# A change to a kernel

A Trainium2 kernel in raw Bass for eight cores. Each change is traced through the code before it is run; then its result is given, and at the end why.

## The inputs

The reference program's inputs, by name, type and shape, before any split over the cores:

~~~text
L0_attn_hidden_states: float32 [8, 2048, 1024]
L0_attn_Wq: float32 [256, 1024]
L0_attn_Wk: float32 [256, 1024]
L0_attn_Wv: float32 [1024, 1024]
L0_attn_Wo: float32 [1024, 1024]
L0_attn_g_weight: float32 [64]
L0_ffn_W1: float32 [4096, 1024]
L0_ffn_b1: float32 [4096]
L0_ffn_W2: float32 [1024, 4096]
L0_ffn_b2: float32 [1024]
~~~

## The kernel

This version passes the check below.

~~~python
import contextlib
import math
import numpy as np
import concourse.bass as bass
import concourse.mybir as mybir
from concourse.bass_utils import run_bass_kernel_spmd
F32 = mybir.dt.float32
BF16 = mybir.dt.bfloat16
AF = mybir.ActivationFunctionType
ALU = mybir.AluOpType
AX = mybir.AxisListType.X
T = 2048
D = 1024
E = 64
FF = 4096
NT = 16
KD = 8
NI = 32
NJ = 32
SC = 1.0 / math.sqrt(32.0)
BI = 4.0 / math.sqrt(32.0)
KB = 1024
SBUF_BASE = 16512
EMPTIED_BY = {"q": "D", "k": "D", "qk": "D", "qg": "A", "qv": "A", "s": "A",
              "vk": "A", "v": "A", "kx": "A", "q2": "A", "vv": "A", "v1": "A", "t": "A",
              "wo": "D", "th": "D"}
TH_SLOT = 26
TH2_J = 20
def ln_tiles(i):
    if i == 0:
        return (5,)
    if i == 1:
        return (6, 7)
    return (i + 6,) if i <= 9 else ()
def turned_first(i):
    return (i + 4,) if i in (1, 2) else (i + 5,) if 3 <= i <= 10 else ()
def turned_late(i):
    return {0: (4,), 2: (7,)}.get(i, ())
def own_unit(n):
    if 16 <= n < 28:
        return ("kx", n)
    return ("v", n) if n % 16 == 15 else ("vk", n)
def side_unit(i):
    B, ph = i // 4, i % 4
    if i < 16:
        base = 16 + 4 * (B - 1)
        if ph == 2:
            return ("qk", B + 1)
        if ph == 3:
            return ("qv" if B else "qg", B + 1)
        if B:
            return (("vv", base), ("v1", base + 2))[ph]
    elif B < 7 and ph in (1, 2):
        return (("qk", "qg")[ph - 1], B + 1)
    return None
def side_value(B):
    return 16 + 4 * (B - 2) + 3
def value_unit(n):
    if not 16 <= n < 28:
        return own_unit(n)
    m, r = divmod(n - 16, 4)
    return (("vv", n), ("vv", n - 1), ("v1", n), ("qv", m + 2))[r]
def square_unit(B):
    return ("qv" if 2 <= B <= 4 else "qg", B)
N_FIRST = 18
N_SETUP = 27
def unit_table():
    order = [("q", 0), ("k", 0), ("qg", 0)]
    for i in range(NI):
        order += [("s", i)]
        if i == 0:
            order += [("vk", 0)]
        order += [("t", t) for t in turned_first(i)]
        if i + 1 < NI:
            order += [own_unit(i + 1)]
            if (i + 1) % 16:
                order += [("q2", i + 1)]
        order += [("t", t) for t in turned_late(i)]
        if i >= 19:
            order += [("wo", i - 3)]
        if side_unit(i) is not None:
            order += [side_unit(i)]
        if i == TH_SLOT:
            order += [("th", 0)]
    return order + [("wo", 29), ("wo", 30), ("wo", 31)]
UNITS = unit_table()
UID = {u: n for n, u in enumerate(UNITS)}
A_DONE = []
D_DONE = []
for _kind, _n in UNITS:
    A_DONE.append((A_DONE[-1] if A_DONE else 0) + (EMPTIED_BY[_kind] == "A"))
    D_DONE.append((D_DONE[-1] if D_DONE else 0) + (EMPTIED_BY[_kind] == "D"))
PAIR_NO = [(n - UID[("s", 31)]) % 2 for n in range(len(UNITS))]
assert PAIR_NO[UID[("wo", 28)]] == 1
PAIR_NO[UID[("wo", 29)]] = 1
PAIR_NO[UID[("wo", 30)]] = 0
PAIR_NO[UID[("wo", 31)]] = 2
LAST_ON_PAIR = [max([m for m in range(n) if PAIR_NO[m] == PAIR_NO[n]], default=None)
                for n in range(len(UNITS))]
LOADS = [("a1", n) for n in range(16)] + [("t1", n) for n in range(13)]
LOADS += [("t2", 0), ("t1", 13), ("t2", 1), ("t1", 14), ("t2", 2), ("t1", 15)]
LOADS += [("t2", n) for n in range(3, 16)]
LID = {x: n for n, x in enumerate(LOADS)}
STG = [n % 2 for n in range(len(LOADS))]
STG[LID[("t2", 14)]] = 1
STG[LID[("t2", 15)]] = 1
ORD = [STG[:n + 1].count(STG[n]) for n in range(len(LOADS))]
Q_BEFORE = {("a1", 2): 3, ("a1", 6): 4, ("a1", 9): 5, ("a1", 13): 6, ("t1", 1): 7}
T_PE = 4
A1_DVE = list(range(10, 16))
A1_ACT = list(range(16, 26))
def updates(i):
    return i + 1 if i < 15 else i
def pair_of(g):
    if g < 4:
        return ("SS", "ST", "ST", "W")[g]
    return ("SS", "ST", "W", "Y")[g % 4]
def build_program():
    nc = bass.Bass("TRN2", target_bir_lowering=False)
    x_d = nc.dram_tensor("x", [T, D], F32, kind="ExternalInput").ap()
    wqk_d = nc.dram_tensor("wqk", [2, 128, KD, 256], F32, kind="ExternalInput").ap()
    wv_d = nc.dram_tensor("wv", [2, KD, 128, 512], F32, kind="ExternalInput").ap()
    wo_d = nc.dram_tensor("wo", [KD, 2, 128, 512], F32, kind="ExternalInput").ap()
    g_d = nc.dram_tensor("g128", [128, 1], F32, kind="ExternalInput").ap()
    w1_d = nc.dram_tensor("w1r", [16, 4, 128, 512], F32, kind="ExternalInput").ap()
    b1_d = nc.dram_tensor("b1r", [128, 32], F32, kind="ExternalInput").ap()
    w2_d = nc.dram_tensor("w2r", [16, 4, 128, 512], F32, kind="ExternalInput").ap()
    b2_d = nc.dram_tensor("b2r", [1, D], F32, kind="ExternalInput").ap()
    out_d = nc.dram_tensor("out", [T, D], F32, kind="ExternalOutput").ap()
    res_scr = nc.dram_tensor("res_scr", [T, D], F32, kind="Internal").ap()
    def at(name, shape, dt, off_kb):
        return nc.alloc_sbuf_tensor_at(name, shape, dt,
                                       offset=SBUF_BASE + int(off_kb * KB))
    xnT = at("xnT", [128, NT, KD, 128], BF16, 0)
    stg = at("stg", [128, 2, 2048], F32, 32)
    consts = at("consts", [128, 384], F32, 204)
    b2bc = at("b2bc", [128, D], BF16, 205.5)
    w1t = at("w1t", [128, 6, KD, 128], BF16, 48)
    hT = at("hT", [128, NJ, T], BF16, 76)
    w2t = ([at(f"w2t{u}", [128, 4, 512], BF16, 60 + 4 * u) for u in range(4)]
           + [at("w2t4", [128, 4, 512], BF16, 52),
              at("w2t5", [128, 4, 512], BF16, 56),
              at("w2t6", [128, 4, 512], BF16, 48)]
           + [at(f"w2t{7 + u}", [128, 4, 512], BF16, 4 * u) for u in range(7)]
           + [at("w2t14", [128, 4, 512], BF16, 64)]
           + [at("w2t15", [128, 4, 512], BF16, 60)])
    stg2 = at("stg2", [128, 2, 2048], F32, 188)
    xs = at("xs", [128, 2, 512], F32, 28)
    res = at("res", [128, 2, 512], F32, 32)
    osb = at("osb", [128, 2, 512], F32, 36)
    rst = at("rst", [128, 2, D], F32, 68)
    wqk = at("wqk_sb", [128, 2, KD, 256], BF16, 76)
    wv = at("wv_sb", [128, 2, KD, 512], BF16, 84)
    xr = at("xr", [128, 4, D], F32, 60)
    xn_tm = at("xn_tm", [128, 2, D], BF16, 200)
    ident = at("ident", [128, 128], BF16, 196.25)
    hio = at("hio", [128, 8], F32, 48.25)
    htmp = at("htmp", [128, 8], F32, 48.5)
    hmask = at("hmask", [128, 8], F32, 48.75)
    wo = at("wo_sb", [128, KD, D], BF16, 100)
    yT = at("yT", [128, NT, KD, 128], BF16, 116)
    qblk = at("qblk", [128, 2, 8, 512], BF16, 148)
    qkT = at("qkT", [128, 2, 2, 512], BF16, 164)
    vk = at("vk", [128, 2, 1024], BF16, 168)
    v2 = at("v2", [128, 12, 512], BF16, 48)
    kf0 = at("kf0", [128, 2, 8, 8, 16], BF16, 172)
    kf1 = at("kf1", [128, 2, 2, 128], BF16, 176)
    qf0 = at("qf0", [128, 2, 8, 128], BF16, 177)
    Am = at("Am", [128, 2, 8, 128], BF16, 181)
    qf1 = at("qf1", [128, 2, 2, 512], BF16, 185)
    st0 = at("st0", [128, 512], BF16, 189)
    st1 = at("st1", [128, 2, 256], BF16, 190)
    ysq = at("ysq", [128, 512], BF16, 191)
    ytm = at("ytm", [128, 2, 512], BF16, 192)
    L0 = at("L0", [128, 8, 8, 16], BF16, 194)
    L1 = at("L1", [128, 8, 8], BF16, 196)
    KX = at("KX", [128, 8, 64], BF16, 196.5)
    tril = at("tril", [128, 128], BF16, 197.5)
    tril05 = at("tril05", [128, 128], BF16, 197.75)
    tio = at("tio", [128, 8, 16], F32, 198)
    Ix = at("Ix", [128, 8, 25], BF16, 198.5)
    Bh = at("Bh", [128, 8], F32, 199)
    mio = at("mio", [128, 2, 4], F32, 199.25)
    mtmp = at("mtmp", [128, 4], F32, 199.5)
    m1 = at("m1", [128, 2, 4], F32, 199.75)
    C_G, C_EPS, C_BI, C_Z, C_O, C_J = 0, 1, 2, 3, 4, 12
    C_S1, C_S2, C_TH, C_T1, C_T1N, C_T2, C_T2N = 5, 6, 7, 8, 9, 10, 11
    C_A1, C_A2 = 16, 32
    C_B1 = 48
    C_ST = 80
    C_MV = 104
    C_SD = 108
    C_RC = 110
    C_SS = 112
    C_SR = 128
    C_RI = 144
    C_ONES = 256
    def cc(col, n=1):
        return consts[:, col:col + n]
    nc.const_aps.register(F32, 0.0, cc(C_Z))
    nc.const_aps.register(F32, 1.0, cc(C_O))
    pSS = nc.alloc_psum_tensor("pSS", [128, 1024], F32)
    pST = nc.alloc_psum_tensor("pST", [128, 1024], F32)
    pY = nc.alloc_psum_tensor("pY", [128, 1024], F32)
    pW = nc.alloc_psum_tensor("pW", [128, 1024], F32)
    PAIR = {"SS": pSS, "ST": pST, "Y": pY, "W": pW}
    def out_bank(n):
        t = (pSS, pSS, pST, pST, pW, pW, pY, pY)[n % 8]
        return t[:, 512 * (n % 2):512 * (n % 2) + 512]
    def bank(key, half=0):
        t = (pSS, pW, pY)[PAIR_NO[UID[key]]]
        return t[:, 512 * half:512 * half + 512]
    def banks(key):
        return (pSS, pW, pY)[PAIR_NO[UID[key]]][:]
    ctx = contextlib.ExitStack()
    def S(name):
        return ctx.enter_context(nc.semaphore(name))
    class Ring:
        def __init__(self, name, k):
            self.s = [S(f"{name}{n}") for n in range(k)]
        def inc(self, dma, i):
            dma.then_inc(self.s[i % len(self.s)], 16)
        def wait_done(self, e, i):
            e.wait_ge(self.s[i % len(self.s)], 16 * (i // len(self.s) + 1))
    dC = S("dC"); dB2 = S("dB2"); dX = Ring("dX", 4); dA2 = Ring("dA2", 2)
    dQK = [S("dQK0"), S("dQK1")]; dV0 = [S("dV0a"), S("dV0b")]; dV1 = [S("dV1a"), S("dV1b")]; dWO = S("dWO")
    dQS = S("dQS"); dQP = S("dQP"); dQR = S("dQR"); dYT = Ring("dYT", 2); dXS = Ring("dXS", 2)
    dRS = Ring("dRS", 2); dRL = Ring("dRL", 2); dO = Ring("dO", 2)
    dL = [S("dL0"), S("dL1")]
    sIO = S("sIO"); sMS = S("sMS"); sSU = S("sSU")
    sLB = S("sLB"); sLA = S("sLA"); sLS = S("sLS"); sLR = S("sLR"); sXN = S("sXN")
    pWU = S("pWU"); pYD = S("pYD"); pU = S("pU"); pH = S("pH")
    pTH = S("pTH"); pO = S("pO"); pT = S("pT")
    aT = S("aT"); aW = S("aW"); aYS = S("aYS"); aRS = S("aRS"); aS0 = S("aS0")
    sA1 = S("sA1"); sA1D = S("sA1D"); sA2 = S("sA2"); aG = S("aG")
    dQM = S("dQM"); dMK = S("dMK"); dW = S("dW"); dKF = S("dKF"); dRD = S("dRD"); dRC = S("dRC")
    dNM = S("dNM"); dS1 = S("dS1"); sTR = S("sTR"); sTH = S("sTH"); sTC = S("sTC")
    sWOG = S("sWOG"); sT1 = S("sT1"); sT2 = S("sT2"); sTA = S("sTA")
    dRB = S("dRB"); dRX = S("dRX"); dOE = S("dOE")
    def load_done(e, key):
        n = LID[key]
        e.wait_ge(dL[STG[n]], 16 * ORD[n])
    def unit_filled(e, key):
        e.wait_ge(pWU, UID[key] + 1)
    def unit_emptied(e, key):
        if EMPTIED_BY[key[0]] == "A":
            e.wait_ge(aW, A_DONE[UID[key]])
        else:
            e.wait_ge(dW, D_DONE[UID[key]])
    def bank_free(e, key):
        m = LAST_ON_PAIR[UID[key]]
        if m is not None:
            unit_emptied(e, UNITS[m])
    def q_ready(e, B):
        unit_emptied(e, ("qk" if B else "q", B))
    def k_ready(e, B):
        unit_emptied(e, ("qk" if B else "k", B))
    TURN = (pW, pSS, pST, pY)
    def turned(e, t):
        if t < T_PE:
            e.wait_ge(aT, t + 1)
        else:
            unit_emptied(e, ("t", t))
    def values(n):
        return v2[:, n - 16, :] if 16 <= n < 28 else vk[:, n % 2, 0:512]
    def q_block(e, B, heads, done):
        q_ready(e, B)
        for h in heads:
            e.dma_start(out=qblk[16 * h:16 * h + 16, B % 2, h, :],
                        in_=qkT[16 * h:16 * h + 16, B % 2, 0, :]).then_inc(done, 16)
    def sync_stream(e):
        def x_in(t):
            dX.inc(e.dma_start(out=xr[:, t % 4, :],
                               in_=x_d[t * 128:(t + 1) * 128, :]), t)
        def x_next(t):
            e.wait_ge(sXN, t + 1)
            if t == 0:
                e.wait_ge(dQK[0], 16)
            elif t <= 2:
                e.wait_ge(dV0[t - 1], 16)
            if t + 4 < NT:
                x_in(t + 4)
        for t in range(4):
            x_in(t)
        e.dma_start(out=cc(C_G), in_=g_d).then_inc(dC, 16)
        e.dma_start(out=consts[:, C_B1:C_B1 + 32], in_=b1_d).then_inc(dC, 16)
        def q_raw(B):
            q_ready(e, B)
            for g in range(2):
                e.dma_start(out=qf1[64:128, B % 2, g, :],
                            in_=qkT[64 * g:64 * g + 64, B % 2, 0, :]).then_inc(dQR, 16)
        def y_out(i):
            e.wait_ge(dNM, i + 1)
            if i >= 2:
                dYT.wait_done(e, i - 2)
            dYT.inc(e.dma_start(
                out=yT[:, i % 16, 4 * (i // 16):4 * (i // 16) + 4, :],
                in_=ytm[:, i % 2, :].rearrange("p (b i) -> p b i", b=4, i=128),
                transpose=True), i)
        def res_out(c):
            unit_emptied(e, ("wo", 16 + c))
            dRS.inc(e.dma_start(out=res_scr[c * 128:(c + 1) * 128, :],
                                in_=rst[:, c % 2, :]), c)
        for t in range(3):
            x_next(t)
        e.wait_ge(sMS, 4)
        q_raw(0)
        for t in (3, 4):
            x_next(t)
        for i in range(NI):
            if i >= 1:
                y_out(i - 1)
            for t in ln_tiles(i):
                x_next(t)
            if side_unit(i) is not None and side_unit(i)[0] == "qk":
                q_block(e, i // 4 + 1, range(4), dQS)
                q_raw(i // 4 + 1)
            if i >= 19:
                res_out(i - 19)
        y_out(31)
        dYT.wait_done(e, 31)
        for n in range(16):
            if n < 3:
                res_out(13 + n)
            if n >= 2:
                e.wait_ge(sA2, n - 1)
            dA2.inc(e.dma_start(
                out=stg2[:, n % 2, :].rearrange("p (m f) -> p m f", m=4, f=512),
                in_=w2_d[n].rearrange("m p f -> p m f")), n)
        def res_in(n):
            t, dh = (n % 16), n // 16
            if n >= 2:
                e.wait_ge(dOE, n - 1)
            dRL.inc(e.dma_start(out=res[:, n % 2, :],
                                in_=res_scr[t * 128:(t + 1) * 128,
                                            dh * 512:(dh + 1) * 512]), n)
            if n >= 2:
                e.wait_ge(dRX, n - 1)
            dXS.inc(e.dma_start(out=xs[:, n % 2, :],
                                in_=x_d[t * 128:(t + 1) * 128,
                                        dh * 512:(dh + 1) * 512]), n)
        def final_out(n):
            t, dh = (n % 16), n // 16
            e.wait_ge(dOE, n + 1)
            dO.inc(e.dma_start(out=out_d[t * 128:(t + 1) * 128,
                                         dh * 512:(dh + 1) * 512],
                               in_=osb[:, n % 2, :]), n)
        e.wait_ge(sT2, 14)
        for c in (14, 15):
            dRS.wait_done(e, c)
        e.wait_ge(pH, 2 * NJ)
        res_in(0)
        res_in(1)
        for n in range(32):
            final_out(n)
            if n + 2 < 32:
                res_in(n + 2)
        for n in (30, 31):
            dO.wait_done(e, n)
    def gp_stream(e):
        e.iota(tio[:].rearrange("p a b -> p (a b)"), [[1, 128]], base=0,
               channel_multiplier=-1,
               allow_small_or_imprecise_dtypes=True).then_inc(sIO, 1)
        e.iota(hio[:], [[-16, 8]], base=0, channel_multiplier=1,
               allow_small_or_imprecise_dtypes=True).then_inc(sIO, 1)
        e.iota(mio[:, 0, :], [[-8, 4]], base=0, channel_multiplier=1,
               allow_small_or_imprecise_dtypes=True).then_inc(sIO, 1)
        e.iota(mio[:, 1, :], [[-16, 4]], base=-64, channel_multiplier=1,
               allow_small_or_imprecise_dtypes=True).then_inc(sIO, 1)
        e.wait_ge(sSU, N_FIRST)
        e.memset(m1[:], 0.0).then_inc(sMS, 1)
        e.memset(kf1[:].rearrange("p a g t -> p (a g t)"), 1.0).then_inc(sMS, 1)
        e.memset(qf1[:].rearrange("p a g t -> p (a g t)"), 1.0).then_inc(sMS, 1)
        e.memset(qblk[:, 1, :, :].rearrange("p h t -> p (h t)").bitcast(F32),
                 0.0).then_inc(sMS, 1)
        for t in range(3):
            dX.wait_done(e, t)
        e.dma_start(out=wqk[:, 0, :, :], in_=wqk_d[0]).then_inc(dQK[0], 16)
        dX.wait_done(e, 3)
        for n in range(2):
            e.dma_start(out=wv[:, 0, 4 * n:4 * n + 4, :],
                        in_=wv_d[0, 4 * n:4 * n + 4].rearrange("k p f -> p k f")
                        ).then_inc(dV0[n], 16)
        def slot(i):
            e.wait_ge(dMK, i + 1)
        for n in range(2):
            slot(n)
            e.dma_start(out=wv[:, 1, 4 * n:4 * n + 4, :],
                        in_=wv_d[1, 4 * n:4 * n + 4].rearrange("k p f -> p k f")
                        ).then_inc(dV1[n], 16)
        q_block(e, 1, range(4, 8), dQP)
        for n, i in enumerate((3, 4, 5, 7)):
            if i == 7:
                q_block(e, 2, range(4, 8), dQP)
            slot(i)
            e.dma_start(
                out=wo[:, 2 * n:2 * n + 2, :].rearrange("p k (h f) -> p (k h) f",
                                                        h=2, f=512),
                in_=wo_d[2 * n:2 * n + 2].rearrange("k h p f -> p (k h) f")
            ).then_inc(dWO, 16)
        slot(8)
        e.dma_start(out=wqk[:, 1, :, :], in_=wqk_d[1]).then_inc(dQK[1], 16)
        e.dma_start(out=b2bc[:], in_=b2_d.broadcast_to([128, D])).then_inc(dB2, 16)
        for n, (kind, u) in enumerate(LOADS):
            if (kind, u) in Q_BEFORE:
                q_block(e, Q_BEFORE[(kind, u)], range(4, 8), dQP)
            before = [m for m in range(n) if STG[m] == STG[n]]
            if before:
                was, wu = LOADS[before[-1]]
                if was == "a1" and wu < len(A1_DVE):
                    e.wait_ge(sA1D, wu + 1)
                elif was == "a1":
                    e.wait_ge(sA1, wu + 1 - len(A1_DVE))
                else:
                    e.wait_ge({"t1": sT1, "t2": sT2}[was], wu + 1)
            src = w1_d[u] if kind in ("a1", "t1") else w2_d[u]
            e.dma_start(out=stg[:, STG[n], :].rearrange("p (m f) -> p m f", m=4, f=512),
                        in_=src.rearrange("m p f -> p m f")).then_inc(dL[STG[n]], 16)
    def vec_stream(e):
        su = [0]
        def pub(ins):
            su[0] += 1
            ins.then_inc(sSU, 1)
        def fence():
            e.wait_ge(sSU, su[0])
        def ln_a(t):
            dX.wait_done(e, t)
            s6 = C_ST + 12 * (t % 2)
            e.bn_stats(cc(s6, 6), xr[:, t % 4, 0:512]).then_inc(sLB, 1)
            e.bn_stats(cc(s6 + 6, 6), xr[:, t % 4, 512:1024]).then_inc(sLB, 1)
            e.wait_ge(sLB, 2 * t + 2)
            e.bn_aggr(cc(C_MV + 2 * (t % 2), 2), cc(s6, 12)).then_inc(sLA, 1)
        def ln_b(t):
            e.wait_ge(sLS, t + 1)
            e.reciprocal(cc(C_RC + t % 2), cc(C_SD + t % 2)).then_inc(sLR, 1)
            if t >= T_PE + 2:
                unit_filled(e, ("t", t - 2))
            elif t >= 2:
                e.wait_ge(pT, t - 1)
            e.wait_ge(sLR, t + 1)
            e.tensor_scalar(xn_tm[:, t % 2, :], xr[:, t % 4, :],
                            cc(C_MV + 2 * (t % 2)), cc(C_RC + t % 2),
                            ALU.subtract, ALU.mult).then_inc(sXN, 1)
        pub(e.memset(cc(C_EPS), 1e-5))
        pub(e.memset(cc(C_BI), BI))
        pub(e.memset(cc(C_Z), 0.0))
        pub(e.memset(cc(C_O), 1.0))
        pub(e.memset(consts[:, C_ONES:C_ONES + 128], 1.0))
        e.wait_ge(sIO, 2)
        t2 = tio[:].rearrange("p a b -> p (a b)")
        pub(e.tensor_single_scalar(ident[:], t2, 0.0, ALU.is_equal))
        pub(e.tensor_single_scalar(Ix[:, :, 0:16], tio[:], 0.0, ALU.is_equal))
        pub(e.tensor_single_scalar(Ix[:, :, 16:25], tio[:, :, 0:9], 0.0,
                                   ALU.is_equal))
        pub(e.tensor_single_scalar(htmp[:], hio[:], 0.0, ALU.is_ge))
        pub(e.tensor_single_scalar(tril[:], t2, 0.0, ALU.is_ge))
        fence()
        pub(e.scalar_tensor_tensor(hmask[:], hio[:], 15.0, htmp[:], ALU.is_le,
                                   ALU.mult))
        pub(e.tensor_reduce(Bh[:], Ix[:, :, 0:16], AX, ALU.add))
        pub(e.tensor_copy(L0[:, :, 0, :], Ix[:, :, 0:16]))
        ixw = Ix[:, :, 1:17]
        window = bass.AP(ixw.tensor, ixw.offset,
                         [list(ixw.ap[0]), [25, 8], [1, 7], [1, 16]])
        pub(e.tensor_tensor(L0[:, :, 1:8, :],
                            Ix[:, :, 0:16].unsqueeze(2).broadcast_to([128, 8, 7, 16]),
                            window, ALU.add))
        pub(e.tensor_tensor(L1[:], Ix[:, :, 0:8], Ix[:, :, 8:16], ALU.add))
        pub(e.tensor_copy(KX[:, :, 0:24], Ix[:, :, 0:24]))
        pub(e.tensor_copy(KX[:, :, 24:48], Ix[:, :, 1:25]))
        fence()
        pub(e.scalar_tensor_tensor(KX[:, :, 48:64], Ix[:, :, 0:16], 2.0,
                                   Bh[:].unsqueeze(2).broadcast_to([128, 8, 16]),
                                   ALU.mult, ALU.subtract))
        assert su[0] == N_FIRST
        ln_a(0)
        ln_a(1)
        ln_b(0)
        ln_a(2)
        ln_b(1)
        ln_a(3)
        ln_b(2)
        ln_b(3)
        e.wait_ge(sIO, 4)
        e.wait_ge(sMS, 1)
        pub(e.tensor_scalar(mtmp[0:32], mio[0:32, 0, :], 0.0, 1.0 / 32, ALU.is_ge,
                            ALU.mult))
        pub(e.tensor_scalar(mtmp[32:64], mio[32:64, 0, :], 32.0, 1.0 / 32, ALU.is_ge,
                            ALU.mult))
        pub(e.tensor_scalar(mtmp[64:128], mio[64:128, 1, :], 0.0, 0.25, ALU.is_ge,
                            ALU.mult))
        fence()
        pub(e.scalar_tensor_tensor(m1[0:32, 0, :], mio[0:32, 0, :], 7.0, mtmp[0:32],
                                   ALU.is_le, ALU.mult))
        pub(e.scalar_tensor_tensor(m1[32:64, 1, :], mio[32:64, 0, :], 39.0,
                                   mtmp[32:64], ALU.is_le, ALU.mult))
        pub(e.scalar_tensor_tensor(
            m1[64:128, :, :], mio[64:128, 1, :].unsqueeze(1).broadcast_to([64, 2, 4]),
            15.0, mtmp[64:128].unsqueeze(1).broadcast_to([64, 2, 4]), ALU.is_le,
            ALU.mult))
        pub(e.memset(m1[32:33, 0, :], 1.0))
        pub(e.memset(m1[0:1, 1, :], 1.0))
        pub(e.tensor_scalar(tril05[:], t2, 0.0, 0.5, ALU.is_ge, ALU.mult))
        assert su[0] == N_SETUP
        def empty_first(kind, half):
            unit_filled(e, (kind, 0))
            e.tensor_copy(qkT[:, 0, half, :], bank((kind, 0))).then_inc(dW, 1)
        def empty_qk(B):
            unit_filled(e, ("qk", B))
            e.tensor_copy(qkT[:, B % 2, :, :].rearrange("p a t -> p (a t)"),
                          banks(("qk", B))).then_inc(dW, 1)
        def features_k(i):
            b = i % 2
            unit_emptied(e, own_unit(i))
            kx = vk[:, b, 512:1024].rearrange("p (h f) -> p h f", h=8, f=64)
            k16 = kx[:, :, 0:16]
            p0 = list(k16.ap[0])
            e.tensor_tensor(kf0[:, b, :, 0, :], k16, kx[:, :, 48:64], ALU.mult)
            e.tensor_tensor(
                kf0[:, b, :, 2:8:2, :],
                bass.AP(k16.tensor, k16.offset, [p0, [64, 8], [0, 3], [1, 16]]),
                bass.AP(k16.tensor, k16.offset + 2, [p0, [64, 8], [2, 3], [1, 16]]),
                ALU.mult)
            e.tensor_tensor(
                kf0[:, b, :, 1:8:2, :],
                bass.AP(k16.tensor, k16.offset, [p0, [64, 8], [0, 4], [1, 16]]),
                bass.AP(k16.tensor, k16.offset + 24, [p0, [64, 8], [2, 4], [1, 16]]),
                ALU.mult)
            o1 = kf1[:, b, :, :]
            q1 = list(o1.ap[0])
            e.tensor_tensor(
                bass.AP(o1.tensor, o1.offset, [q1, [160, 2], [8, 4], [1, 8]]),
                bass.AP(k16.tensor, k16.offset, [p0, [256, 2], [64, 4], [1, 8]]),
                bass.AP(k16.tensor, k16.offset + 8, [p0, [256, 2], [64, 4], [1, 8]]),
                ALU.mult)
            e.tensor_copy(
                bass.AP(o1.tensor, o1.offset + 64, [q1, [128, 2], [16, 4], [1, 16]]),
                bass.AP(k16.tensor, k16.offset, [p0, [256, 2], [64, 4], [1, 16]])
            ).then_inc(dKF, 1)
        def rms_and_scale(i):
            b = i % 2
            e.wait_ge(aRS, i + 1)
            ri = cc(C_RI + 8 * b, 8)
            e.reciprocal(ri, cc(C_SR + 8 * b, 8)).then_inc(dRC, 1)
            if i >= 2:
                dYT.wait_done(e, i - 2)
            e.wait_ge(dRC, i + 1)
            e.tensor_tensor(
                ytm[:, b, :].rearrange("p (h f) -> p h f", h=8, f=E),
                pY[:, 512 * b:512 * b + 512].rearrange("p (h f) -> p h f", h=8, f=E),
                ri.unsqueeze(2).broadcast_to([128, 8, E]), ALU.mult).then_inc(dNM, 1)
        def empty_wo(i):
            c = i - 16
            unit_filled(e, ("wo", i))
            if c >= 2:
                dRS.wait_done(e, c - 2)
            e.tensor_copy(rst[:, c % 2, :], banks(("wo", i))).then_inc(dW, 1)
        def abs_sum(key, col):
            load_done(e, key)
            e.tensor_reduce(cc(col), stg[:, STG[LID[key]], :], AX, ALU.add,
                            apply_absolute_value=True).then_inc(sA1D, 1)
        def abs_sum2(n):
            dA2.wait_done(e, n)
            e.tensor_reduce(cc(C_A2 + n), stg2[:, n % 2, :], AX, ALU.add,
                            apply_absolute_value=True).then_inc(sA2, 1)
        def threshold(src, n, col):
            e.tensor_scalar(cc(C_TH), src, 1.0 / (FF * D), 1e-8, ALU.mult,
                            ALU.max).then_inc(sTH, 1)
            e.wait_ge(sTH, n + 1)
            e.tensor_scalar(cc(col), cc(C_TH), 0.5, None, ALU.mult).then_inc(sTC, 1)
            e.tensor_scalar(cc(col + 1), cc(C_TH), -0.5, None,
                            ALU.mult).then_inc(sTC, 1)
            e.wait_ge(sTC, 2 * n + 2)
        tern = [0]
        def ternary(dst, key, col, done, part=slice(0, 2048)):
            load_done(e, key)
            src = stg[:, STG[LID[key]], part]
            dst = dst[:, part]
            e.tensor_single_scalar(dst, src, cc(col + 1), ALU.is_lt).then_inc(sTA, 1)
            tern[0] += 1
            e.wait_ge(sTA, tern[0])
            last = e.scalar_tensor_tensor(dst, src, cc(col), dst, ALU.is_gt,
                                          ALU.subtract)
            if part.stop == 2048:
                last.then_inc(done, 1)
        def ternary1(u, part=slice(0, 2048)):
            if u >= 3:
                e.wait_ge(pH, 4 * (u - 2))
            s = (2 * u) % 6
            ternary(w1t[:, s:s + 2, :, :].rearrange("p s k f -> p (s k f)"),
                    ("t1", u), C_T1, sT1, part)
        def ternary2(u):
            if u == 0:
                for c in (14, 15):
                    dRS.wait_done(e, c)
            if u >= 4:
                e.wait_ge(pH, {4: 56, 5: 60}.get(u, 64))
            if u >= 14:
                e.wait_ge(pO, 16)
            ternary(w2t[u][:].rearrange("p j f -> p (j f)"), ("t2", u), C_T2, sT2)
        empty_first("q", 0)
        q_ready(e, 0)
        for h in range(8):
            e.tensor_scalar(qblk[:, 0, h, :], qkT[:, 0, 0, :], hmask[:, h:h + 1], None,
                            ALU.mult).then_inc(dQM, 1)
        empty_first("k", 1)
        ln_a(4)
        e.wait_ge(sMS, 2)
        for i in range(NI):
            B = i // 4
            b = i % 2
            unit_emptied(e, ("s", i))
            e.tensor_tensor(Am[:, b, :, :], Am[:, b, :, :],
                            tril[:].unsqueeze(1).broadcast_to([128, 8, 128]),
                            ALU.mult).then_inc(dMK, 1)
            if i == 0:
                ln_b(4)
                features_k(0)
            for t in ln_tiles(i)[:1]:
                ln_a(t)
            if i >= 1:
                rms_and_scale(i - 1)
            if (i + 1) % 16 < 15 and i + 1 < NI:
                features_k(i + 1)
            for t in ln_tiles(i)[:1]:
                ln_b(t)
            if i % 16 < 15:
                e.wait_ge(pU, updates(i))
                e.tensor_tensor(
                    st1[:].rearrange("p g (j f) -> p g j f", j=4, f=E),
                    pST[:, 512:1024].rearrange("p (g j f) -> p g j f", g=2, j=4, f=E),
                    m1[:].unsqueeze(3).broadcast_to([128, 2, 4, E]),
                    ALU.mult).then_inc(dS1, 1)
            if i >= 19:
                empty_wo(i - 3)
            if side_unit(i) is not None and side_unit(i)[0] == "qk":
                empty_qk(B + 1)
            if i in A1_DVE:
                n = A1_DVE.index(i)
                abs_sum(("a1", n), C_A1 + n)
            e.wait_ge(aYS, i + 1)
            e.tensor_reduce(cc(C_SS + 8 * b, 8),
                            ysq[:].rearrange("p (h f) -> p h f", h=8, f=E),
                            AX, ALU.add).then_inc(dRD, 1)
            for t in ln_tiles(i)[1:]:
                ln_a(t)
                ln_b(t)
            if i in (16, 17):
                e.wait_ge(dWO, 64)
                e.wait_ge(dC, 32)
                for k in range(4 * (i - 16), 4 * (i - 16) + 4):
                    e.tensor_scalar(wo[:, k, :], wo[:, k, :], cc(C_G), None,
                                    ALU.mult).then_inc(sWOG, 1)
            if i == TH_SLOT - 1:
                e.wait_ge(sA1, len(A1_ACT))
                e.wait_ge(sA1D, len(A1_DVE))
                e.tensor_reduce(cc(C_S1), cc(C_A1, 16), AX, ALU.add).then_inc(sTR, 1)
            if i == TH_SLOT:
                unit_filled(e, ("th", 0))
                e.tensor_copy(cc(C_S1), bank(("th", 0))[:, 0:1]).then_inc(dW, 1)
                unit_emptied(e, ("th", 0))
                threshold(cc(C_S1), 0, C_T1)
            if i in (28, 29):
                ternary1(0, slice(1024 * (i - 28), 1024 * (i - 27)))
            if i in (30, 31):
                ternary1(1, slice(1024 * (i - 30), 1024 * (i - 29)))
        rms_and_scale(31)
        for i in (29, 30, 31):
            empty_wo(i)
        ternary1(2)
        for u in range(3, 11):
            ternary1(u)
            abs_sum2(2 * (u - 3))
            abs_sum2(2 * (u - 3) + 1)
        ternary1(11)
        e.wait_ge(sA2, 16)
        e.tensor_reduce(cc(C_S2), cc(C_A2, 16), AX, ALU.add).then_inc(sTR, 1)
        e.wait_ge(pTH, 1)
        threshold(PAIR[pair_of(2 * TH2_J)][:, 0:1], 1, C_T2)
        ternary1(12)
        ternary2(0)
        ternary1(13)
        ternary2(1)
        ternary1(14)
        ternary2(2)
        ternary1(15)
        for u in range(3, 14):
            ternary2(u)
        e.wait_ge(dB2, 16)
        for n in range(32):
            dh = n // 16
            if n == 16:
                ternary2(14)
                ternary2(15)
            dRL.wait_done(e, n)
            e.tensor_tensor(res[:, n % 2, :], res[:, n % 2, :],
                            b2bc[:, dh * 512:dh * 512 + 512], ALU.add).then_inc(dRB, 1)
            dXS.wait_done(e, n)
            e.wait_ge(dRB, n + 1)
            e.tensor_tensor(res[:, n % 2, :], res[:, n % 2, :], xs[:, n % 2, :],
                            ALU.add).then_inc(dRX, 1)
            e.wait_ge(pO, n + 1)
            if n >= 2:
                dO.wait_done(e, n - 2)
            e.wait_ge(dRX, n + 1)
            e.tensor_tensor(osb[:, n % 2, :], out_bank(n), res[:, n % 2, :],
                            ALU.add).then_inc(dOE, 1)
    def sca_stream(e):
        e.wait_ge(sSU, 4)
        e.activation(cc(C_J), cc(C_Z), AF.Sqrt)
        def ln_sqrt(t):
            e.wait_ge(sLA, t + 1)
            e.activation(cc(C_SD + t % 2), cc(C_MV + 2 * (t % 2) + 1), AF.Sqrt,
                         bias=cc(C_EPS)).then_inc(sLS, 1)
        def empty_own(n):
            key = own_unit(n)
            unit_filled(e, key)
            if key[0] == "vk":
                ins = e.copy(vk[:, n % 2, :], banks(key))
            elif key[0] == "v":
                ins = e.copy(vk[:, n % 2, 0:512], bank(key))
            else:
                ins = e.copy(vk[:, n % 2, 512:1024], bank(key))
            ins.then_inc(aW, 1)
        def empty_turned(t):
            unit_filled(e, ("t", t))
            e.copy(xnT[:, t, :, :].rearrange("p k f -> p (k f)"),
                   banks(("t", t))).then_inc(aW, 1)
        def features_q(n):
            unit_filled(e, ("q2", n))
            e.activation(qf0[:, n % 2, :, :].rearrange("p h f -> p (h f)"),
                         banks(("q2", n)), AF.Square).then_inc(aW, 1)
        def empty_side(key):
            kind, n = key
            unit_filled(e, key)
            if kind == "vv":
                ins = e.copy(v2[:, n - 16:n - 14, :].rearrange("p c f -> p (c f)"),
                             banks(key))
            elif kind == "v1":
                ins = e.copy(v2[:, n - 16, :], bank(key))
            else:
                e.activation(qf1[0:32, n % 2, 0, :], bank(key)[0:32, :], AF.Square)
                ins = e.activation(qf1[32:64, n % 2, 1, :], bank(key)[32:64, :],
                                   AF.Square)
                if kind == "qv":
                    ins = e.copy(values(side_value(n)), bank(key, 1))
            ins.then_inc(aW, 1)
        def rms_sqrt(i):
            e.wait_ge(dRD, i + 1)
            e.activation(cc(C_SR + 8 * (i % 2), 8), cc(C_SS + 8 * (i % 2), 8), AF.Sqrt,
                         scale=1.0 / E, bias=cc(C_EPS)).then_inc(aRS, 1)
        def abs_sum(key, col, done):
            load_done(e, key)
            buf = stg[:, STG[LID[key]], :]
            e.activation(buf, buf, AF.Abs, accum_out=cc(col)).then_inc(done, 1)
        def turn_out(t):
            e.wait_ge(pT, t + 1)
            e.copy(xnT[:, t, :, :].rearrange("p k f -> p (k f)"),
                   TURN[t][:]).then_inc(aT, 1)
        ln_sqrt(0)
        for t in range(1, 4):
            ln_sqrt(t)
            turn_out(t - 1)
        turn_out(3)
        e.wait_ge(sMS, 3)
        empty_side(("qg", 0))
        for i in range(NI):
            b = i % 2
            unit_filled(e, ("s", i))
            e.activation(Am[:, b, :, :].rearrange("p h f -> p (h f)"),
                         banks(("s", i)), AF.Square, bias=cc(C_BI),
                         scale=SC).then_inc(aW, 1)
            if i == 0:
                ln_sqrt(4)
                empty_own(0)
            for t in turned_first(i):
                empty_turned(t)
            if i >= 1:
                rms_sqrt(i - 1)
            if i + 1 < NI:
                empty_own(i + 1)
            for t in ln_tiles(i)[:1]:
                ln_sqrt(t)
            if i % 16 < 15:
                e.wait_ge(pU, updates(i))
                e.mul(st0[:], pST[:, 0:512], 1.0 / 32).then_inc(aS0, 1)
            if (i + 1) % 16 and i + 1 < NI:
                features_q(i + 1)
            for t in turned_late(i):
                empty_turned(t)
            if i in A1_ACT:
                n = len(A1_DVE) + A1_ACT.index(i)
                abs_sum(("a1", n), C_A1 + n, sA1)
            e.wait_ge(pYD, i + 1)
            e.activation(ysq[:], pY[:, 512 * b:512 * b + 512],
                         AF.Square).then_inc(aYS, 1)
            if side_unit(i) is not None and side_unit(i)[0] != "qk":
                empty_side(side_unit(i))
            for t in ln_tiles(i)[1:]:
                ln_sqrt(t)
        rms_sqrt(31)
        e.wait_ge(dC, 32)
        for j in range(NJ):
            for p in range(2):
                g = 2 * j + p
                e.wait_ge(pH, g + 1)
                e.activation(hT[:, j, 1024 * p:1024 * p + 1024], PAIR[pair_of(g)][:],
                             AF.Gelu, bias=cc(C_B1 + j)).then_inc(aG, 1)
    def ten_stream(e):
        def proj_q_or_k(dst, B, o):
            hf, t0 = B // 4, 4 * (B % 4)
            for kd in range(KD):
                mm = e.matmul(dst, wqk[:, hf, kd, o:o + 128],
                              xnT[:, t0:t0 + 4, kd, :],
                              start=(kd == 0), stop=(kd == KD - 1))
            return mm
        def proj_v(dst, n):
            hf, c = n // 16, n % 16
            for sem in (dV0, dV1)[hf]:
                e.wait_ge(sem, 16)
            turned(e, c)
            for kd in range(KD):
                mm = e.matmul(dst, xnT[:, c, kd, :], wv[:, hf, kd, :],
                              start=(kd == 0), stop=(kd == KD - 1))
            return mm
        def own(n):
            key = own_unit(n)
            B, c4 = n // 4, n % 4
            bank_free(e, key)
            if key[0] != "kx":
                mm = proj_v(bank(key), n)
            if key[0] != "v":
                k_ready(e, B)
                mm = e.matmul(bank(key, 1 if key[0] == "vk" else 0),
                              qkT[:, B % 2, 1, 128 * c4:128 * c4 + 128],
                              KX[:].rearrange("p h f -> p (h f)"),
                              start=True, stop=True)
            mm.then_inc(pWU, 1)
        def spread_q(n):
            key = ("q2", n)
            B, c4 = n // 4, n % 4
            bank_free(e, key)
            q_ready(e, B)
            for h in range(8):
                mm = e.matmul(banks(key)[:, 128 * h:128 * h + 128],
                              L0[:, h, :, :].rearrange("p o i -> p (o i)"),
                              qkT[:, B % 2, 0, 128 * c4:128 * c4 + 128],
                              start=True, stop=True)
            mm.then_inc(pWU, 1)
        def turn(dst, t):
            e.wait_ge(sXN, t + 1)
            for kd in range(KD):
                mm = e.matmul(dst[:, 128 * kd:128 * kd + 128],
                              xn_tm[:, t % 2, 128 * kd:128 * kd + 128], ident[:],
                              start=True, stop=True)
            return mm
        def turn_unit(t):
            bank_free(e, ("t", t))
            turn(banks(("t", t)), t).then_inc(pWU, 1)
        def first(kind, o):
            key = (kind, 0)
            if kind == "q":
                e.wait_ge(dQK[0], 16)
                for t in range(4):
                    turned(e, t)
            proj_q_or_k(bank(key), 0, o).then_inc(pWU, 1)
        def side(key):
            kind, n = key
            bank_free(e, key)
            if kind == "qk":
                if n == 4:
                    e.wait_ge(dQK[1], 16)
                for t in range(4 * (n % 4), 4 * (n % 4) + 4):
                    turned(e, t)
                proj_q_or_k(bank(key, 0), n, 0)
                mm = proj_q_or_k(bank(key, 1), n, 128)
            elif kind == "vv":
                proj_v(bank(key, 0), n)
                mm = proj_v(bank(key, 1), n + 1)
            elif kind == "v1":
                mm = proj_v(bank(key), n)
            else:
                q_ready(e, n)
                mm = e.matmul(bank(key)[0:64, :], L1[:].rearrange("p h i -> p (h i)"),
                              qkT[:, n % 2, 0, :], start=True, stop=True)
                if kind == "qv":
                    mm = proj_v(bank(key, 1), side_value(n))
            mm.then_inc(pWU, 1)
        def scores(i):
            B, c4 = i // 4, i % 4
            key = ("s", i)
            bank_free(e, key)
            if c4 == 0:
                if B == 0:
                    e.wait_ge(dQM, 8)
                else:
                    e.wait_ge(dQS, 64 * B)
                    e.wait_ge(dQP, 64 * B)
                k_ready(e, B)
            for n in range(2):
                mm = e.matmul(bank(key, n),
                              qkT[:, B % 2, 1, 128 * c4:128 * c4 + 128],
                              qblk[:, B % 2, 4 * n:4 * n + 4,
                                   128 * c4:128 * c4 + 128],
                              start=True, stop=True)
            mm.then_inc(pWU, 1)
        def y_before(i):
            b, B, c4 = i % 2, i // 4, i % 4
            yb = pY[:, 512 * b:512 * b + 512]
            if i >= 2:
                e.wait_ge(dNM, i - 1)
            unit_emptied(e, value_unit(i))
            e.matmul(yb, tril05[:], values(i), start=True, stop=False,
                     skip_group_check=True)
            if i % 16 == 0:
                return
            unit_emptied(e, ("q2", i))
            if c4 == 0 or i % 16 == 1:
                unit_emptied(e, square_unit(B))
                e.wait_ge(dQR, 32 * (B + 1))
            e.wait_ge(aS0, updates(i - 1))
            e.wait_ge(dS1, updates(i - 1))
            for g in range(2):
                e.matmul(yb[:, 256 * g:256 * g + 256],
                         qf1[:, B % 2, g, 128 * c4:128 * c4 + 128],
                         st1[:, g, :], start=False, stop=False,
                         skip_group_check=True)
            for h in range(8):
                e.matmul(yb[:, E * h:E * h + E], qf0[:, b, h, :],
                         st0[:, E * h:E * h + E], start=False, stop=False,
                         skip_group_check=True)
        def y_within(i):
            b = i % 2
            yb = pY[:, 512 * b:512 * b + 512]
            e.wait_ge(dMK, i + 1)
            for h in range(8):
                mm = e.matmul(yb[:, E * h:E * h + E], Am[:, b, h, :],
                              values(i)[:, E * h:E * h + E], start=False, stop=True,
                              skip_group_check=True)
            mm.then_inc(pYD, 1)
        def update(i):
            b = i % 2
            first = i % 16 == 0
            e.wait_ge(dKF, updates(i))
            for h in range(8):
                e.matmul(pST[:, E * h:E * h + E],
                         kf0[:, b, h, :, :].rearrange("p o i -> p (o i)"),
                         values(i)[:, E * h:E * h + E], start=(first and h == 0),
                         stop=True, skip_group_check=True)
            for g in range(2):
                mm = e.matmul(pST[:, 512 + 256 * g:768 + 256 * g], kf1[:, b, g, :],
                              values(i)[:, 256 * g:256 * g + 256],
                              start=(first and g == 0), stop=True,
                              skip_group_check=True)
            mm.then_inc(pU, 1)
        def proj_out(i):
            key = ("wo", i)
            c = i - 16
            if i == 30:
                e.wait_ge(aG, 1)
            elif i == 31:
                e.wait_ge(dNM, 32)
            else:
                bank_free(e, key)
            dYT.wait_done(e, i)
            e.wait_ge(sWOG, KD)
            for dh in range(2):
                for k in range(KD):
                    mm = e.matmul(bank(key, dh), yT[:, c, k, :],
                                  wo[:, k, 512 * dh:512 * dh + 512],
                                  start=(k == 0), stop=(k == KD - 1))
            mm.then_inc(pWU, 1)
        e.wait_ge(sSU, N_FIRST)
        for t in range(T_PE):
            turn(TURN[t][:], t).then_inc(pT, 1)
        first("q", 0)
        first("k", 128)
        side(("qg", 0))
        for i in range(NI):
            more = i + 1 < NI
            scores(i)
            if i == 0:
                own(0)
                own(1)
                e.wait_ge(sSU, N_SETUP)
            for t in turned_first(i):
                turn_unit(t)
            y_before(i)
            if more and i:
                own(i + 1)
            if i % 16 < 15:
                update(i)
            if (i + 1) % 16 and more:
                spread_q(i + 1)
            for t in turned_late(i):
                turn_unit(t)
            y_within(i)
            if i >= 19:
                proj_out(i - 3)
            if side_unit(i) is not None:
                side(side_unit(i))
            if i == TH_SLOT:
                bank_free(e, ("th", 0))
                e.wait_ge(sTR, 1)
                e.matmul(bank(("th", 0))[:, 0:1], consts[:, C_ONES:C_ONES + 128],
                         cc(C_S1), start=True, stop=True).then_inc(pWU, 1)
        def up(j):
            e.wait_ge(sT1, j // 2 + 1)
            for p in range(2):
                g = 2 * j + p
                if g == 0:
                    unit_emptied(e, ("s", 31))
                elif g == 2:
                    e.wait_ge(aG, 2)
                elif g in (3, 4, 7):
                    unit_emptied(e, ("wo", {3: 29, 4: 30, 7: 31}[g]))
                elif g >= 5:
                    e.wait_ge(aG, g - (2 if g < 7 else 3))
                ps = PAIR[pair_of(g)]
                if j == TH2_J and p == 0:
                    e.wait_ge(sTR, 2)
                    e.matmul(ps[:, 0:1], consts[:, C_ONES:C_ONES + 128], cc(C_S2),
                             start=True, stop=True).then_inc(pTH, 1)
                    e.wait_ge(sTH, 2)
                for half in range(2):
                    tb = 2 * p + half
                    for kd in range(KD):
                        mm = e.matmul(ps[:, 512 * half:512 * half + 512],
                                      w1t[:, j % 6, kd, :],
                                      xnT[:, 4 * tb:4 * tb + 4, kd, :],
                                      start=(kd == 0), stop=(kd == KD - 1))
                mm.then_inc(pH, 1)
        up(0)
        proj_out(29)
        proj_out(30)
        up(1)
        proj_out(31)
        for j in range(2, NJ):
            up(j)
        def down_free(n):
            if n < 8:
                e.wait_ge(aG, 61 + n // 2)
            else:
                e.wait_ge(dOE, n - 7)
        def down(n, j):
            t, dh = n % 16, n // 16
            return e.matmul(out_bank(n), hT[:, j, 128 * t:128 * t + 128],
                            w2t[8 * dh + j // 4][:, j % 4, :],
                            start=(j == 0), stop=(j == NJ - 1))
        for dh in range(2):
            n0 = 16 * dh
            for j in range(NJ):
                if j % 4 == 0:
                    e.wait_ge(sT2, 8 * dh + j // 4 + 1)
                for n in range(n0, n0 + 8):
                    if j == 0:
                        down_free(n)
                    mm = down(n, j)
                    if j == NJ - 1:
                        mm.then_inc(pO, 1)
            for n in range(n0 + 8, n0 + 16):
                down_free(n)
                for j in range(NJ):
                    mm = down(n, j)
                mm.then_inc(pO, 1)
    with ctx:
        with nc.Block() as block:
            block.sync(sync_stream)
            block.tensor(ten_stream)
            block.vector(vec_stream)
            block.scalar(sca_stream)
            block.gpsimd(gp_stream)
    return nc
def kernel(L0_attn_hidden_states, L0_attn_Wq, L0_attn_Wk, L0_attn_Wv,
           L0_attn_Wo, L0_attn_g_weight, L0_ffn_W1, L0_ffn_b1, L0_ffn_W2,
           L0_ffn_b2):
    def f32(a):
        return np.asarray(a, dtype=np.float32)
    def packed(a):
        return np.ascontiguousarray(a)
    x = packed(f32(L0_attn_hidden_states))
    wq = f32(L0_attn_Wq).T.reshape(KD, 128, 2, 128)
    wk = f32(L0_attn_Wk).T.reshape(KD, 128, 2, 128)
    wqk = packed(np.concatenate([wq, wk], axis=3).transpose(2, 1, 0, 3))
    wv = packed(f32(L0_attn_Wv).T.reshape(KD, 128, 2, 512).transpose(2, 0, 1, 3))
    wo = packed(f32(L0_attn_Wo).T.reshape(KD, 128, 2, 512).transpose(0, 2, 1, 3))
    g128 = packed(np.tile(f32(L0_attn_g_weight), 2).reshape(128, 1))
    w1r = packed(f32(L0_ffn_W1).T.reshape(KD, 128, 16, 2, 128)
                 .transpose(2, 1, 3, 0, 4).reshape(16, 128, 4, 512)
                 .transpose(0, 2, 1, 3))
    b1r = packed(f32(L0_ffn_b1).reshape(32, 128).T)
    w2r = packed(f32(L0_ffn_W2).T.reshape(8, 4, 128, 2, 512)
                 .transpose(3, 0, 2, 1, 4).reshape(16, 128, 4, 512)
                 .transpose(0, 2, 1, 3))
    b2r = packed(f32(L0_ffn_b2).reshape(1, D))
    nc = build_program()
    shared = {"wqk": wqk, "wv": wv, "wo": wo, "g128": g128, "w1r": w1r,
              "b1r": b1r, "w2r": w2r, "b2r": b2r}
    in_maps = [dict(shared, x=packed(x[c])) for c in range(8)]
    res = run_bass_kernel_spmd(nc, in_maps, core_ids=list(range(8)))
    out = np.stack([np.asarray(r["out"], dtype=np.float32)
                    for r in res.results], axis=0)
    return out
~~~

## The check

Each version is built for the chip and then run in the instruction-level simulator with its race detector on. The run must end, and the outputs must be finite and agree with the reference within bounds. A version can fail by a data race, a semaphore race, a deadlock, NaN or inf, wrong values, a read of memory that it has not written, or a refusal by the build. The simulator fills memory that was never written with NaN and refuses most reads of bytes that still belong to an earlier tile.

## Change 1, to the kernel above

~~~diff
--- before.py
+++ after.py
@@ -973,6 +973,12 @@
         e.wait_ge(sSU, N_FIRST)
         for t in range(T_PE):
             turn(TURN[t][:], t).then_inc(pT, 1)
+            if t == 3:
+                e.wait_ge(aT, 3)
+            for _ in range((5, 5, 2, 2)[t]):
+                e.matmul((pY, pST)[t // 3][:, 0:512], ident[:],
+                         L0[:, 0:4, :, :].rearrange("p h o i -> p (h o i)"),
+                         start=True, stop=True)
         first("q", 0)
         first("k", 128)
         side(("qg", 0))
~~~

### Trace

1. The diff has one hunk, in `ten_stream`'s first loop. After each `turn(TURN[t][:], t).then_inc(pT, 1)` it adds 5, 5, 2 and 2 matmuls for t = 0, 1, 2, 3. They have stationary `ident`, moving `L0[:, 0:4]` and `start=True, stop=True`, and carry no increment. The destination is `(pY, pST)[t // 3][:, 0:512]`: pY bank 0 for t = 0..2, pST bank 0 for t = 3. At t = 3 `e.wait_ge(aT, 3)` precedes them. No semaphore gains an increment.

2. Operand shapes. `ident` is [128, 128] BF16. `L0` is [128, 8, 8, 16] BF16, so `L0[:, 0:4, :, :]` is [128, 4, 8, 16], and "p h o i -> p (h o i)" is contiguous and 512 wide. The output is [128, 512] F32, 2048 bytes, exactly one bank. All operands start at partition 0, the inputs lie in SBUF, and the Trainium skill's matmul limit of 512 output columns is met, not exceeded.

3. Are `ident` and `L0` written before the first added read? Counting `pub` calls: five memsets, `ident` sixth, two `Ix`, `htmp`, `tril` (10), `hmask`, `Bh`, `L0[:, :, 0, :]` (13), `L0[:, :, 1:8, :]` (14), `L1`, then three `KX` (18). The tensor stream opens with `e.wait_ge(sSU, N_FIRST)`, that is 18, with all 18 increments attached to their vector instructions. Rows o = 0 and o = 1..7 together cover every byte of the slice, and the values are 0, 1 or 2, so the products are finite.

4. Does anything read or write pY while the dummies of t = 0, 1, 2 run? TURN is (pW, pSS, pST, pY), so the scalar engine reads pW, pSS and pST for tiles 0..2, all other banks. The first reader of pY is `turn_out(3)`, which waits `pT` = 4. That increment sits on the last matmul of `turn(pY, 3)`, issued after all twelve dummies. The skill's TensorE page has matmuls starting and completing in program order, so the dummies land first. Each of the eight tile-3 matmuls has `start=True` and overwrites its 128 columns, leaving no dummy value in pY.

5. For t = 3 the target pST bank 0 held tile 2, read by `turn_out(2)` through `e.copy(...).then_inc(aT, 1)`. Is 3 the right count? `aT` rises only in `turn_out`, in order 0, 1, 2, 3; value 3 means that the pST copy is complete. Meanwhile `turn_out(3)` may still be reading pY, a different pair of banks. Waiting for 4 is unnecessary here.

6. Could that new wait cycle? `turn_out(2)` needs `pT` = 3, given by `turn(2)`, already issued, and the preceding `ln_sqrt(3)`, needing `sLA` = 4. `ln_a(3)` follows `ln_b(1)` on the vector queue and needs only `dX` tile 3, loaded at the start of the sync stream. `ln_b(2)` needs `pT` = 1 and `ln_b(3)` needs `pT` = 2; both increments sit on transposes ahead of the wait. Nothing upstream depends on a later tensor instruction, so the value arrives.

7. Do stale pST contents or bits leak into the state? `update(0)` issues h = 0 with `start=(first and h == 0)` true. By the PSUM page it clears the whole bank on all written quadrants; h = 1..7 then overwrite clear columns. The g half uses bank 1, which the dummies never touch, and has its own start at g = 0. No reader of pST comes before `pU` = 1. At i = 16 the same restart happens.

8. pY later: `y_before(0)` starts with `tril05` over all 512 columns of bank 0 with `start=True`, after `first("q", 0)` waited `turned(3)`, `aT` = 4. Thus the reading of tile 3 is over as well.

9. Are `then_inc` placements disturbed? `turn` returns its own last matmul, so `pT` still counts transposes only; `xn_tm` reuse via `e.wait_ge(pT, t - 1)` in `ln_b` is unchanged. The bytes of `ident` and `L0` are first overwritten through `stg2`, after `dYT.wait_done(e, 31)`, downstream of `pYD` increments on later matmuls that complete after the dummies.

10. Weighing: no fault was reached. The riskiest access is the pST dummy against the scalar copy of tile 2, closed by `e.wait_ge(aT, 3)`; next is the accumulator state, closed by the start flag in `update(0)`. The forecast is that the version passes.

Verdict before the run: it passes the check (chance of passing: 96 in 100).

### Result

The version passed the check. It also gave the right result on a Trainium2 chip.

## Why change 1 passed

A near version failed with a data race:

~~~text
RaceCondition: Single-core race (core 0)
WRITE(xn_tm_73) without proper synchronization with prior op READ(xn_tm_73) which is PE instruction #13, but this WRITE is only synchronized with PE instructions through #8.
Prior Instruction I-571 :  PE Matmult out=[dt.float32@pY_set:[[1024, 128], [1, 512]]] in=[dt.bfloat16@xn_tm_73_set:[[2048, 128], [1, 512]], dt.bfloat16@ident_74_set:[[128, 128], [1, 128]]] start_tensor_calc=True stop_tensor_calc=True tile_size=(128, 128) tile_position=(0, 0) 
[cut]
~~~

From that version to this one:

~~~diff
--- before.py
+++ after.py
@@ -977,5 +977,6 @@
                 e.wait_ge(aT, 3)
             for _ in range((5, 5, 2, 2)[t]):
-                e.matmul((pY, pST)[t // 3][:, 0:512], ident[:], xn_tm[:, t % 2, 0:512],
+                e.matmul((pY, pST)[t // 3][:, 0:512], ident[:],
+                         L0[:, 0:4, :, :].rearrange("p h o i -> p (h o i)"),
                          start=True, stop=True)
         first("q", 0)
~~~

The easiest place to break is the operand of the added matmuls, because they stand after the increment that frees their neighbours' input. `turn(TURN[t][:], t).then_inc(pT, 1)` puts `pT` on the last of eight transposes, and `ln_b` rewrites `xn_tm[:, t % 2, :]` after `e.wait_ge(pT, t - 1)`.

The near version read `xn_tm[:, t % 2, 0:512]` in the dummies. For t = 0 the transposes are PE instructions 1 to 8 and the dummies 9 to 13. `ln_b(2)` waits for `pT` at 1, so its write is ordered "only" through #8, while #13 still reads the slot. The message prints that read, pY and both numbers; that the write is `ln_b(2)` is likely, since the excerpt does not name the writer.

Here the dummies read `L0[:, 0:4, :, :]` and `ident`, complete before `e.wait_ge(sSU, N_FIRST)` lets the tensor queue start and first overwritten when `stg2` is loaded, after `dYT.wait_done(e, 31)`. The rule, from the code and the message: an increment covers only work up to its own instruction.

For the outputs, `e.wait_ge(aT, 3)` orders the pST dummies after the copy of tile 2, and start flags discard the results. A version without that wait was not run.

The trace in hindsight. Steps 3 and 9 decided it: the operands are complete before the start and not rewritten until `stg2` is loaded, while `pT` still counts transposes.

Step 3, "0, 1 or 2": the two summed diagonals are 1 to 7 columns apart modulo 16 and never meet, so `L0` holds only 0 and 1.
Step 6, "needing only `dX` tile 3": `ln_a(3)` also waits `sLB` at 8, met by its own queue's eight `bn_stats`.
Step 7, "No reader of pST comes before `pU` = 1": `turn_out(2)` reads pST at `pT` = 3; after the dummies the claim holds.

None touches the outcome. The passes in simulator and on chip settle the `aT` cycle doubt of step 6 and the stale-accumulator doubt of step 7 for this version.

To carry over. When dummy matmuls are added after an instruction that carries a semaphore increment, check whether any buffer they read is released by that increment, and whether their output bank is still being copied out.
